# A change to a kernel

A Trainium2 kernel in raw Bass. Each change is traced through the code before it is run; then its result is given, and at the end why.

## The inputs

The reference program's inputs, by name, type and shape:

~~~text
dense_ctx: float32 [1024, 16]
ids: int32 [1024, 32]
tbl_0: float32 [12500, 16]
tbl_1: float32 [125000, 16]
tbl_2: float32 [12500, 16]
tbl_3: float32 [12500, 16]
tbl_4: float32 [1000, 16]
tbl_5: float32 [1250, 16]
tbl_6: float32 [1250, 16]
tbl_7: float32 [1250, 16]
tbl_8: float32 [125000, 16]
tbl_9: float32 [1250, 16]
tbl_10: float32 [1250, 16]
tbl_11: float32 [1250, 16]
tbl_12: float32 [1000, 16]
tbl_13: float32 [1000, 16]
tbl_14: float32 [12500, 16]
tbl_15: float32 [1000, 16]
tbl_16: float32 [1000, 16]
tbl_17: float32 [125000, 16]
tbl_18: float32 [1000, 16]
tbl_19: float32 [1000, 16]
tbl_20: float32 [12500, 16]
tbl_21: float32 [12500, 16]
tbl_22: float32 [1250, 16]
tbl_23: float32 [1250, 16]
tbl_24: float32 [1000, 16]
tbl_25: float32 [12500, 16]
tbl_26: float32 [125000, 16]
tbl_27: float32 [12500, 16]
tbl_28: float32 [12500, 16]
tbl_29: float32 [1000, 16]
tbl_30: float32 [1000, 16]
tbl_31: float32 [125000, 16]
W_top1: float32 [208, 512]
b_top1: float32 [512]
W_top2: float32 [512, 256]
b_top2: float32 [256]
W_top3: float32 [256, 1]
L0_rec_W0: float32 [32, 32, 64]
L0_rec_W1: float32 [32, 64, 64]
L0_rec_W2: float32 [32, 64, 64]
~~~

## The kernel

This version passes the check below.

~~~python
from contextlib import ExitStack
import concourse.bass as bass
from concourse import mybir
F32 = mybir.dt.float32
I32 = mybir.dt.int32
ALU = mybir.AluOpType
ACT = mybir.ActivationFunctionType
AX_X = mybir.AxisListType.X
P = 128
BATCH = 1024
FIELDS = 32
DIM = 16
HK = 64
LAYERS = 3
THREADS = 2
ROWS = 32
COLS = ROWS * DIM
UNITS = BATCH // (THREADS * ROWS)
TILES = BATCH // P
STEPS = FIELDS // 2
B_GATHER = P // FIELDS
GATHERS = ROWS // B_GATHER
Q = P // FIELDS
Q_APART = STEPS // 2
KEPT = 2 * FIELDS + Q_APART
BLOCK = 4
BLOCKS = STEPS // BLOCK
FIRST_STEP = {1: 0, 2: 2 * BLOCK}
DOUBLES = STEPS // 2
AHEAD = 2
SUM_TILES = 4
L0_STEPS = SUM_TILES + 1
PARTNER, PARTNER_APART = 4, 12
BY_PRODUCTS = frozenset((0, j) for j in range(4, 16, 2))
DVE_RING = 10
WARM_UP = 16
UNIT_SLOTS = 2 * STEPS + L0_STEPS
DELTA = 20
L2_SLOT = STEPS + L0_STEPS
LEAD = 5
SPLIT_BEGIN, SPLIT_PACE, SPLIT_L2 = DELTA - 15.5, 0.66, DELTA - 4
H1, H2 = 512, 256
REST = HK + DIM
MLP_CHUNKS = ((0, 512), (512, 384), (896, 128))
MLP_PARTS = [(layer, j) for layer, width in ((1, H1), (2, H2)) for j in range(width // HK)] + [(3, 0)]
MLP_STEPS = {1: 2, 2: H1 // P, 3: H2 // P}
MLP_LOADS = 16 * 6
def begin(c, j):
    return DELTA * c + UNIT_SLOTS * j
def split(c, j, layer):
    return (c, j) == (0, 0) and layer < 2
def sum_slot(c, j):
    if j < 0:
        return (-6, SPLIT_BEGIN + 4)[c]
    if j == 0:
        return begin(c, 0) + (20, 10)[c]
    return begin(c, j) + (10 if (c, j) == (0, 1) else 4)
def l0_slot(c, j):
    if j < 0:
        return (-L0_STEPS, SPLIT_L2 - 1.1)[c]
    return begin(c, j) + (26 if (c, j) == (0, 0) else STEPS)
def evac0_slot(c, j):
    if j < 0:
        return (-0.2, begin(1, 0) - 0.2)[c]
    return begin(c, j) + (32 if (c, j) == (0, 0) else 29)
def step_slot(c, j, layer, i):
    at = begin(c, j)
    if split(c, j, layer):
        return at + SPLIT_BEGIN + SPLIT_PACE * i
    if (c, j, layer) == (0, 0, 2):
        return at + SPLIT_L2 + i + (L0_STEPS if i >= 10 else 0)
    return at + (layer - 1) * L2_SLOT + i
def pool_doubles(c, j, layer):
    if j == 0 and layer == 1:
        return ()
    if j + AHEAD >= UNITS:
        return {1: (3, 6), 2: (3, 7)}[layer]
    return {1: (6,), 2: ((3, 7), (3, 7) if (0, j) in BY_PRODUCTS else (5,))[c]}[layer]
def by_pool(c, j, layer, i):
    return i // 2 in pool_doubles(c, j, layer)
def dve_positions(c, j, layer):
    return [i for i in range(STEPS) if not by_pool(c, j, layer, i)]
def dve_before(c, j, layer, i=0):
    whole = sum(len(dve_positions(c, n, l)) for n in range(j) for l in (1, 2))
    if layer == 2:
        whole += len(dve_positions(c, j, 1))
    return whole + sum(n < i for n in dve_positions(c, j, layer))
def pool_before(c, j, layer, i=0):
    whole = sum(len(pool_doubles(c, n, l)) for n in range(j) for l in (1, 2))
    if layer == 2:
        whole += len(pool_doubles(c, j, 1))
    return whole + sum(2 * d < i for d in pool_doubles(c, j, layer))
def dve_groups(c, j, layer):
    return [(i, 2) for i in range(0, STEPS, 2) if not by_pool(c, j, layer, i)]
def pairs_slot(c, j):
    return begin(c, j) + 6
def squares_before(c, j):
    return sum(1 if (d, n) in BY_PRODUCTS else 3 for n in range(j + 1) for d in range(THREADS) if (n, d) < (j, c))
def sums_before(c, j):
    return sum(4 * ((d, n) not in BY_PRODUCTS) for n in range(j + 1) for d in range(THREADS) if (n, d) < (j, c))
def products_before(c, j):
    return sum((c, n) in BY_PRODUCTS for n in range(j))
def squares_of_sums(c, j):
    return 0 if (c, j) in BY_PRODUCTS else squares_before(c, j) + 1
def mlp_plan():
    first = [begin(c, UNITS - 1) + STEPS for c in range(THREADS)]
    last = [begin(c, UNITS) for c in range(THREADS)]
    layer1, layer2 = range(H1 // HK), range(H1 // HK, (H1 + H2) // HK)
    end = len(MLP_PARTS) - 1
    runs = [(0, first[0], [(0, i) for i in layer1[0:2]]),
            (1, first[1], [(0, i) for i in layer1[2:4]]),
            (0, last[0], [(0, i) for i in layer1[4:8]] + [(0, i) for i in layer2[0:2]]),
            (0, last[1], [(0, layer2[2])] + [(1, i) for i in layer1[0::2]] + [(2, i) for i in layer1[0::2]]
             + [(1, i) for i in layer2[0::2]] + [(0, end)] + [(2, i) for i in layer2[0::2]] + [(1, end), (2, end)]),
            (1, last[1], [(0, layer2[3])] + [(1, i) for i in layer1[1::2]] + [(2, i) for i in layer1[1::2]]
             + [(1, i) for i in layer2[1::2]] + [(2, i) for i in layer2[1::2]])]
    plan = []
    for half, at, parts in runs:
        for n, i in parts:
            steps = MLP_STEPS[MLP_PARTS[i][0]]
            one = MLP_CHUNKS[n][1] / COLS
            plan.append((at, one, half, n, i))
            at += steps * one
    return sorted(plan)
def mlp_done_order():
    ends = [(at + one * (MLP_STEPS[MLP_PARTS[i][0]] - 1), at, n, i, half) for at, one, half, n, i in mlp_plan()]
    return [(end + 1.2, n, i, half) for end, at, n, i, half in sorted(ends)]
def in_order(works):
    return [work[1:] for work in sorted(works, key=lambda work: work[0])]
def units():
    return [(c, j) for j in range(UNITS) for c in range(THREADS)]
def pe_order():
    works = []
    for c, j in [(c, -1) for c in range(THREADS)] + units():
        at = begin(c, j)
        if j >= 0:
            works += [(step_slot(c, j, layer, i), "step", c, j, layer, i) for layer in (1, 2) for i in range(STEPS)]
        if j + 1 < UNITS:
            if (c, j + 1) not in BY_PRODUCTS:
                works.append((sum_slot(c, j) + 0.5, "sums", c, j + 1, 0, 0))
            works += [(l0_slot(c, j) + i, "layer0", c, j + 1, 0, i) for i in range(L0_STEPS)]
    for number, (at, one, half, n, i) in enumerate(mlp_plan()):
        works += [(at + one * k, "mlp", number, half, n, i, k) for k in range(MLP_STEPS[MLP_PARTS[i][0]])]
    return in_order(works)
def z_slot(layer, tile):
    j = 2 * tile + 1
    return {0: evac0_slot(1, j - 1) + 4, 1: begin(1, j) + STEPS + 5, 2: begin(1, j + 1) + 2}[layer]
def act_order():
    works = []
    for c, j in [(c, -1) for c in range(THREADS)] + units():
        at = begin(c, j)
        if j >= 0:
            works.append((SPLIT_L2 - 1.1 if (c, j) == (0, 0) else at + STEPS, "finish", 1, c, j))
            works.append((at + UNIT_SLOTS, "finish", 2, c, j))
        if j + 1 < UNITS:
            works.append((sum_slot(c, j) + 1.5, "squares", 0, c, j + 1))
            works.append((evac0_slot(c, j), "finish", 0, c, j + 1))
    works += [(z_slot(layer, tile) + 1, "place", layer, tile, 0) for layer in range(LAYERS) for tile in range(TILES)]
    works += [(at, "mlp", half, n, i) for at, n, i, half in mlp_done_order()]
    return in_order(works)
def dve_order():
    works = []
    for c, j in units():
        at = begin(c, j)
        works += [(step_slot(c, j, 1, i) - LEAD, "product", c, j, 1, i, width) for i, width in dve_groups(c, j, 1)]
        earliest = SPLIT_L2 - 2 if (c, j) == (0, 0) else at + STEPS + 2.5
        works += [(max(step_slot(c, j, 2, i) - LEAD, earliest + i / 100), "product", c, j, 2, i, width)
                  for i, width in dve_groups(c, j, 2)]
        if (c, j + 1) in BY_PRODUCTS:
            works.append((pairs_slot(c, j), "pairs", c, j + 1, 0, 0, 0))
    works += [(z_slot(layer, tile), "sum", layer, tile, 0, 0, 0) for layer in range(LAYERS) for tile in range(TILES)]
    return in_order(works)
def pool_order():
    works = []
    for c, j in units():
        at = begin(c, j)
        works += [(at + 2 * d - 5, "product", c, j, 1, d) for d in pool_doubles(c, j, 1)]
        works += [(max(step_slot(c, j, 2, 2 * d) - 5, SPLIT_L2 + 1 if (c, j) == (0, 0) else at + 20), "product", c, j, 2, d)
                  for d in pool_doubles(c, j, 2)]
        if j + AHEAD < UNITS:
            first, pace = ((SPLIT_L2 + 2, 1.6), (SPLIT_L2 + 14, 1.9))[c] if j == 0 else (at - 3, 3.7)
            works += [(first + pace * e, "gather", c, j + AHEAD, 0, e) for e in range(GATHERS)]
    return in_order(works)
def sp_order():
    works = []
    for c, j in units():
        at = begin(c, j)
        if j + 1 < UNITS:
            works.append((at + 22, "block", c, j + 1, 2))
            works.append((at + 26, "block", c, j + 1, 3))
        if j + 2 < UNITS:
            works.append((at + 28, "stage", c, j + 2, 0))
            works.append((at + 30, "block", c, j + 2, 0))
            if (c, j + 2) in BY_PRODUCTS:
                works.append((at + 32, "partners", c, j + 2, 0))
            works.append((at + 34, "block", c, j + 2, 1))
    works.append((begin(0, UNITS - 1) + 1, "mlp", 0, 0, 0))
    return in_order(works)
def cin_tower(nc, dense_ctx, ids, base, table, w_top1, b_top1, w_top2, b_top2, w_top3,
              w0_ab, w0_ba, w0_diag, w0_near, w0_far, in_pair, of_field, w1, w2, ident, out):
    with ExitStack() as ctx:
        def sb(name, shape, dt=F32):
            return ctx.enter_context(nc.sbuf_tensor(name, shape, dt))
        def psum(name, shape):
            return ctx.enter_context(nc.psum_tensor(name, shape, F32))
        def sem(name):
            return ctx.enter_context(nc.semaphore(name))
        def sems(name):
            return [sem(f"{name}{c}") for c in range(THREADS)]
        x0_rows = nc.dram_tensor("x0_rows", (THREADS * UNITS * KEPT, COLS), F32, kind="Internal").ap()
        x0_wide = sb("x0_wide", [P, THREADS, 6, BLOCK * COLS])
        dve_ring = sb("dve_ring", [P, THREADS, DVE_RING, COLS])
        pool_ring = sb("pool_ring", [P, THREADS, 2, COLS])
        gathered = sb("gathered", [P, THREADS, 2, GATHERS * DIM])
        pair_squares = sb("pair_squares", [P, THREADS, SUM_TILES, COLS])
        own_squares = sb("own_squares", [P, THREADS, COLS])
        x_sb = sb("x_sb", [P, 2, THREADS, COLS])
        layer_out = sb("layer_out", [P, LAYERS, 2, COLS])
        z_half = sb("z_half", [P, LAYERS, 2, ROWS])
        features = sb("features", [P, 2, BATCH])
        w0_sb = sb("w0_sb", [P, SUM_TILES, HK])
        w0d_sb = sb("w0d_sb", [P, HK])
        w0p_sb = sb("w0p_sb", [P, SUM_TILES, HK])
        w0p_diag = sb("w0p_diag", [P, HK])
        in_pair_sb = sb("in_pair_sb", [P, P])
        w_sb = [sb(f"w_sb{l}", [P, STEPS, HK]) for l in (1, 2)]
        ident_sb = sb("ident_sb", [P, P])
        idx = sb("idx", [P, THREADS * UNITS, GATHERS], I32)
        base_sb = sb("base_sb", [P, GATHERS], I32)
        acc = [psum(f"acc{i}", [P, COLS]) for i in range(2)]
        sums_ps = psum("sums_ps", [P, 2, COLS])
        x_ps = psum("x_ps", [P, 4, COLS])
        BANK = {(2, 0): 0, (1, 1): 1, (2, 1): 2, (1, 0): 3}
        w0b_sb = pool_ring[:, 0, 0, 0:SUM_TILES * HK].rearrange("p (t k) -> p t k", k=HK)
        of_field_sb = pool_ring[:, 0, 1, :].rearrange("p (t n) -> p t n", n=P)
        w0f_sb = pool_ring[:, 1, 1, 0:SUM_TILES * HK].rearrange("p (t k) -> p t k", k=HK)
        dense = pool_ring[:, 1, 0, 0:TILES * DIM].rearrange("p (t f) -> p t f", f=DIM)
        free0 = x0_wide[:, 0, 0:2, :].rearrange("p a n -> p (a n)")
        taken = [0]
        def mlp(n, rows=P):
            taken[0] += n
            return free0[0:rows, taken[0] - n:taken[0]]
        wt1 = mlp(2 * H1).rearrange("p (c j) -> p c j", c=2)
        wt2 = mlp(H1 // P * H2).rearrange("p (c j) -> p c j", j=H2)
        wt3 = mlp(H2 // P)
        b1 = mlp(H1 // HK)
        b2 = mlp(H2 // HK)
        y_sb = mlp(BATCH, 1)
        h1 = x0_wide[:, 1, 0:2, :].rearrange("p a (c n) -> p (a c) n", n=BATCH)
        h2 = pair_squares[:, 0].rearrange("p (c s) n -> p c (s n)", c=H2 // P)
        mlp_banks = [sums_ps[:, 0, :], sums_ps[:, 1, :], x_ps[:, BANK[1, 0], :], x_ps[:, BANK[2, 0], :]]
        mlp_starts = [(n, i) for _, _, _, n, i in mlp_plan()]
        mlp_ends = [(n, i) for _, n, i, _ in mlp_done_order()]
        def mlp_bank(n, i):
            return mlp_banks[mlp_starts.index((n, i)) % len(mlp_banks)]
        def mlp_count(n, i):
            return mlp_ends.index((n, i)) + 1
        weights = sem("weights")
        weights_b = sem("weights_b")
        pair_weights = sem("pair_weights")
        step_weights = sem("step_weights")
        w0_added = sem("w0_added")
        w0_halved = sem("w0_halved")
        w0_summed = sem("w0_summed")
        idx_loaded = sem("idx_loaded")
        idx_made = sem("idx_made")
        rows_gathered = [sems(f"rows_gathered{h}_") for h in range(2)]
        x0_staged = sems("x0_staged")
        near_loaded = sems("near_loaded")
        x0_loaded = [sems(f"x0_loaded{i}_") for i in range(6)]
        sums_made = sem("sums_made")
        squares_made = sem("squares_made")
        partners_loaded = sems("partners_loaded")
        partners_placed = sems("partners_placed")
        pairs_made = sems("pairs_made")
        dve_made = sems("dve_made")
        dve_used = sems("dve_used")
        pool_made = sems("pool_made")
        pool_used = sems("pool_used")
        layer0_done = sems("layer0_done")
        x_ps_made = {l: sems(f"x_ps_made{l}_") for l in (1, 2)}
        x_sb_made = {l: sems(f"x_sb_made{l}_") for l in (1, 2)}
        out_made = [sems(f"out_made{l}_") for l in range(LAYERS)]
        z_half_made = [sem(f"z_half_made{l}") for l in range(LAYERS)]
        z_made = [sem(f"z_made{l}") for l in range(LAYERS)]
        dense_loaded = sem("dense_loaded")
        mlp_loaded = sem("mlp_loaded")
        dense_turned = sem("dense_turned")
        dense_made = sem("dense_made")
        mlp_done = sem("mlp_done")
        hidden_made = sem("hidden_made")
        y_written = sem("y_written")
        def block_slot(j, block):
            return 2 * (j % 2) + block if block < 2 else 2 + block
        def block_loads(j, block):
            return 16 * (j + 1 if block >= 2 else j // 2 + 1)
        def wait_block(eng, c, j, block):
            eng.wait_ge(x0_loaded[block_slot(j, block)][c], block_loads(j, block))
        def wait_first_step(eng, c, j):
            eng.wait_ge(near_loaded[c], 16 * (j + 1))
        def wait_layer(eng, layer, c, j):
            if layer == 0:
                eng.wait_ge(layer0_done[c], j + 1)
            elif by_pool(c, j, layer, STEPS - 1):
                eng.wait_ge(pool_used[c], pool_before(c, j, layer, STEPS))
            else:
                eng.wait_ge(dve_used[c], dve_before(c, j, layer, STEPS))
        def step_at(layer, i):
            return (FIRST_STEP[layer] + i) % STEPS
        def x0_step(c, j, layer, i, width=1):
            t = step_at(layer, i)
            return x0_wide[:, c, block_slot(j, t // BLOCK), (t % BLOCK) * COLS:(t % BLOCK + width) * COLS]
        def partner_steps(c):
            return pair_squares[:, c, SUM_TILES - 1, :]
        def sum_banks(c, j):
            if (c, j) == (1, 0):
                return BANK[1, 1]
            return BANK[2, 0] if c == 0 and j != 1 else BANK[2, 1]
        def out_half(c):
            return slice(c * HK, (c + 1) * HK)
        def made_in(c, j, layer):
            if split(c, j, layer):
                first, second = slice(0, COLS // 2), slice(COLS // 2, COLS)
                return [(first, acc[0][out_half(0), first]), (second, acc[1][out_half(1), second])]
            return [(slice(0, COLS), acc[j % 2][out_half(c), :])]
        block = ctx.enter_context(nc.Block())
        @block.sync
        def _(sp):
            def rows_of(c, j):
                return x0_rows[(THREADS * j + c) * KEPT:(THREADS * j + c + 1) * KEPT, :]
            def stage(c, j):
                sp.wait_ge(rows_gathered[j % 2][c], 16 * GATHERS * (j // 2 + 1))
                rows, wide = rows_of(c, j), GATHERS * DIM
                sp.dma_start(bass.AP(rows.tensor, rows.offset, [[wide, P], [FIELDS * COLS, 2], [1, wide]]),
                             gathered[:, c, j % 2, :].unsqueeze(1).broadcast_to([P, 2, wide])).then_inc(x0_staged[c], 16)
                again = Q_APART * B_GATHER
                sp.dma_start(bass.AP(rows.tensor, rows.offset + 2 * FIELDS * COLS, [[wide, again], [1, wide]]),
                             gathered[0:again, c, j % 2, :]).then_inc(x0_staged[c], 16)
            def load_partners(c, j):
                rows = rows_of(c, j)
                sp.wait_ge(layer0_done[c], j)
                sp.dma_start(partner_steps(c),
                             bass.AP(rows.tensor, rows.offset + PARTNER * COLS,
                                     [[COLS, FIELDS], [PARTNER_APART * COLS, Q], [1, COLS]])).then_inc(partners_loaded[c], 16)
            def load_steps(c, j, t, n, done):
                rows = rows_of(c, j)
                src = bass.AP(rows.tensor, rows.offset + t * COLS,
                              [[COLS, FIELDS], [Q_APART * COLS, Q], [1, n * COLS]])
                sp.dma_start(x0_step(c, j, 1, t, n), src).then_inc(done, 16)
            def load_first_step(c, j):
                load_steps(c, j, 0, 1, near_loaded[c])
            def load_block(c, j, blk):
                first = 1 if blk == 0 else 0
                load_steps(c, j, blk * BLOCK + first, BLOCK - first, x0_loaded[block_slot(j, blk)][c])
            def block_read(c, j, blk):
                last = (BLOCK * blk - FIRST_STEP[2]) % STEPS + BLOCK
                sp.wait_ge(dve_made[c], dve_before(c, j, 2, last))
                if pool_before(c, j, 2, last):
                    sp.wait_ge(pool_made[c], pool_before(c, j, 2, last))
            sp.dma_start(idx[:], ids).then_inc(idx_loaded, 16)
            sp.dma_start(base_sb[:], base).then_inc(idx_loaded, 16)
            sp.dma_start(dense, dense_ctx.rearrange("(t p) f -> p t f", p=P)).then_inc(dense_loaded, 16)
            sp.dma_start(ident_sb[:], ident).then_inc(weights, 16)
            sp.dma_start(w0_sb[:], w0_ab).then_inc(weights_b, 16)
            sp.dma_start(w0b_sb, w0_ba).then_inc(weights_b, 16)
            sp.dma_start(of_field_sb, of_field).then_inc(weights, 16)
            sp.dma_start(w0d_sb[:], w0_diag).then_inc(weights, 16)
            sp.dma_start(in_pair_sb[:], in_pair).then_inc(weights, 16)
            sp.dma_start(w_sb[0][:], w1).then_inc(step_weights, 16)
            sp.dma_start(w_sb[1][:], w2).then_inc(step_weights, 16)
            sp.dma_start(w0p_sb[:], w0_near).then_inc(pair_weights, 16)
            sp.dma_start(w0f_sb, w0_far).then_inc(pair_weights, 16)
            sp.dma_start(w0p_diag[:], w0_diag).then_inc(pair_weights, 16)
            stage(0, 0)
            sp.wait_ge(x0_staged[0], 32)
            load_first_step(0, 0)
            load_block(0, 0, 0)
            load_block(0, 0, 1)
            load_block(0, 0, 2)
            stage(1, 0)
            sp.wait_ge(x0_staged[1], 32)
            load_first_step(1, 0)
            load_block(0, 0, 3)
            load_block(1, 0, 0)
            load_block(1, 0, 1)
            stage(0, 1)
            sp.wait_ge(x0_staged[0], 64)
            load_first_step(0, 1)
            load_block(1, 0, 2)
            load_block(1, 0, 3)
            stage(1, 1)
            sp.wait_ge(x0_staged[1], 64)
            load_first_step(1, 1)
            load_block(0, 1, 0)
            load_block(0, 1, 1)
            load_block(1, 1, 0)
            load_block(1, 1, 1)
            for work, c, j, blk in in_order_of_sp:
                if work == "stage":
                    stage(c, j)
                elif work == "partners":
                    load_partners(c, j)
                elif work == "block":
                    if blk < 2:
                        block_read(c, j - 2, blk)
                        if blk == 0:
                            sp.wait_ge(x0_staged[c], 32 * (j + 1))
                            load_first_step(c, j)
                    else:
                        block_read(c, j - 1, blk)
                    load_block(c, j, blk)
                else:
                    block_read(0, UNITS - 2, 1)
                    sp.dma_start(wt1[:, 0, :], w_top1[0:P, :]).then_inc(mlp_loaded, 16)
                    sp.dma_start(wt1[0:REST, 1, :], w_top1[P:, :]).then_inc(mlp_loaded, 16)
                    sp.dma_start(wt2, w_top2.rearrange("(c p) j -> p c j", p=P)).then_inc(mlp_loaded, 16)
                    sp.dma_start(wt3, w_top3).then_inc(mlp_loaded, 16)
                    sp.dma_start(b1, b_top1).then_inc(mlp_loaded, 16)
                    sp.dma_start(b2, b_top2).then_inc(mlp_loaded, 16)
            for n, (first, rows) in enumerate(MLP_CHUNKS):
                sp.wait_ge(hidden_made, mlp_count(n, len(MLP_PARTS) - 1))
                sp.dma_start(out[first:first + rows, :].rearrange("n a -> a n"),
                             y_sb[:, first:first + rows]).then_inc(y_written, 16)
            sp.wait_ge(y_written, 16 * len(MLP_CHUNKS))
        @block.gpsimd
        def _(pool):
            def gather(c, j, e):
                if e == 0 and j >= 2:
                    pool.wait_ge(x0_staged[c], 32 * (j - 1))
                unit = THREADS * j + c
                pool.indirect_dma_start(
                    gathered[:, c, j % 2, e * DIM:(e + 1) * DIM], None, table,
                    bass.IndirectOffsetOnAxis(ap=idx[:, unit, e:e + 1], axis=0)).then_inc(rows_gathered[j % 2][c], 16)
            def product(c, j, layer, d):
                if d == pool_doubles(c, j, layer)[0]:
                    pool.wait_ge(x_sb_made[layer][c], 2 * (j + 1))
                if layer == 1:
                    wait_block(pool, c, j, 2 * d // BLOCK)
                n = pool_before(c, j, layer, 2 * d)
                if n:
                    pool.wait_ge(pool_used[c], n)
                nc.gpsimd.tensor_tensor(
                    pool_ring[:, c], x0_step(c, j, layer, 2 * d, 2).rearrange("p (s n) -> p s n", n=COLS),
                    x_sb[:, layer - 1, c, :].unsqueeze(1).broadcast_to([P, 2, COLS]),
                    ALU.mult).then_inc(pool_made[c], 1)
            pool.wait_ge(idx_loaded, 32)
            nc.gpsimd.tensor_tensor(idx[:, 0, :], idx[:, 0, :], base_sb[:], ALU.add).then_inc(idx_made, 1)
            pool.wait_ge(idx_made, 1)
            for e in range(GATHERS):
                gather(0, 0, e)
            rest = base_sb[:].unsqueeze(1).broadcast_to([P, THREADS * UNITS - 1, GATHERS])
            nc.gpsimd.tensor_tensor(idx[:, 1:, :], idx[:, 1:, :], rest, ALU.add).then_inc(idx_made, 1)
            pool.wait_ge(idx_made, 2)
            for c, j in ((1, 0), (0, 1), (1, 1)):
                for e in range(GATHERS):
                    gather(c, j, e)
            pool.wait_ge(w0_summed, 1)
            pool.wait_ge(w0_added, 2)
            for work, c, j, layer, i in in_order_of_pool:
                if work == "gather":
                    gather(c, j, i)
                else:
                    product(c, j, layer, i)
        @block.scalar
        def _(act):
            def squares(c, j):
                if (c, j) in BY_PRODUCTS:
                    act.wait_ge(partners_loaded[c], 16 * (products_before(c, j) + 1))
                    act.wait_ge(squares_made, squares_before(c, j))
                    nc.scalar.copy(sums_ps[:, 0, :], partner_steps(c)).then_inc(partners_placed[c], 1)
                    act.wait_ge(layer0_done[c], j)
                else:
                    act.wait_ge(sums_made, sums_before(c, j) + 4)
                    bank = sum_banks(c, j)
                    nc.scalar.activation(pair_squares[:, c, 0:2, :], x_ps[:, bank:bank + 2, :],
                                         ACT.Square).then_inc(squares_made, 1)
                    nc.scalar.activation(pair_squares[:, c, 2:4, :], sums_ps[:], ACT.Square).then_inc(squares_made, 1)
                wait_first_step(act, c, j)
                nc.scalar.activation(own_squares[:, c, :], x0_step(c, j, 1, 0), ACT.Square,
                                     scale=Q ** -0.5).then_inc(squares_made, 1)
            def finish(layer, c, j):
                h, tile = j % 2, j // 2
                wait_layer(act, layer, c, j)
                if layer == 0 and c == 0 and j > 0 and squares_of_sums(1, j):
                    act.wait_ge(squares_made, squares_of_sums(1, j))
                if layer == 0 and c == 1 and 0 < j < UNITS - 1 and squares_of_sums(0, j + 1):
                    act.wait_ge(squares_made, squares_of_sums(0, j + 1))
                if layer == 1 and j < UNITS - 1 and (c, j) != (0, 0) and squares_of_sums(c, j + 1):
                    act.wait_ge(squares_made, squares_of_sums(c, j + 1))
                if layer < 2:
                    for half in range(2):
                        for cols, part in made_in(c, j, layer):
                            done = nc.scalar.activation(x_ps[out_half(half), BANK[layer + 1, c], cols], part, ACT.Relu)
                        done.then_inc(x_ps_made[layer + 1][c], 1)
                if tile > 0:
                    act.wait_ge(z_half_made[layer], tile)
                for cols, part in made_in(c, j, layer):
                    done = nc.scalar.activation(layer_out[out_half(c), layer, h, cols], part, ACT.Relu)
                done.then_inc(out_made[layer][c], 1)
                if layer < 2:
                    act.wait_ge(out_made[layer][c], j + 1)
                    for half in range(2):
                        nc.scalar.copy(x_sb[out_half(half), layer, c, :],
                                       layer_out[out_half(c), layer, h, :]).then_inc(x_sb_made[layer + 1][c], 1)
            def place(layer, tile):
                act.wait_ge(z_half_made[layer], tile + 1)
                rows = slice(HK, P) if layer == 1 else slice(0, HK)
                to = features[rows, layer // 2, tile * P:(tile + 1) * P].rearrange("k (h c r) -> k h c r", h=2, c=2)
                for c in range(THREADS):
                    nc.scalar.copy(to[:, :, c, :], z_half[out_half(c), layer, :, :]).then_inc(z_made[layer], 1)
            def hidden(half, n, i):
                (layer, j), (first, rows) = MLP_PARTS[i], MLP_CHUNKS[n]
                act.wait_ge(mlp_done, mlp_count(n, i))
                bank = mlp_bank(n, i)
                if layer == 3:
                    nc.scalar.copy(y_sb[:, first:first + rows], bank[0:1, 0:rows]).then_inc(hidden_made, 1)
                else:
                    bias, dst = ((b1, h1), (b2, h2))[layer - 1]
                    nc.scalar.activation(dst[out_half(j % 2), j // 2, first:first + rows], bank[out_half(half), 0:rows],
                                         ACT.Relu, bias=bias[out_half(half), j:j + 1]).then_inc(hidden_made, 1)
            act.wait_ge(w0_added, 1)
            nc.scalar.mul(w0_sb[:], w0_sb[:], 0.5).then_inc(w0_halved, 1)
            act.wait_ge(dense_turned, 1)
            for h in range(2):
                nc.scalar.copy(features[HK:REST, 1, h * COLS:(h + 1) * COLS], sums_ps[0:DIM, h, :]).then_inc(dense_made, 1)
            for work, *at in in_order_of_act:
                if work == "squares":
                    squares(*at[1:])
                elif work == "finish":
                    finish(*at)
                elif work == "place":
                    place(*at[:2])
                else:
                    hidden(*at)
        @block.vector
        def _(dve):
            def product(c, j, layer, i, width):
                if i == dve_groups(c, j, layer)[0][0]:
                    dve.wait_ge(x_ps_made[layer][c], 2 * (j + 1))
                if layer == 1 and (i % BLOCK == 0 or by_pool(c, j, layer, i - 1)):
                    wait_block(dve, c, j, i // BLOCK)
                    if i == 0:
                        wait_first_step(dve, c, j)
                n = dve_before(c, j, layer, i)
                if n + width > DVE_RING:
                    dve.wait_ge(dve_used[c], n + width - DVE_RING)
                slot = n % DVE_RING
                nc.vector.tensor_tensor(
                    dve_ring[:, c, slot:slot + width, :],
                    x0_step(c, j, layer, i, width).rearrange("p (s n) -> p s n", n=COLS),
                    x_ps[:, BANK[layer, c], :].unsqueeze(1).broadcast_to([P, width, COLS]),
                    ALU.mult).then_inc(dve_made[c], width)
            def pairs(c, j):
                wait_first_step(dve, c, j)
                wait_block(dve, c, j, 0)
                dve.wait_ge(partners_placed[c], products_before(c, j) + 1)
                dve.wait_ge(layer0_done[c], j)
                nc.vector.tensor_tensor(
                    pair_squares[:, c],
                    x0_step(c, j, 1, 0, SUM_TILES).rearrange("p (s n) -> p s n", n=COLS),
                    sums_ps[:, 0, :].unsqueeze(1).broadcast_to([P, SUM_TILES, COLS]),
                    ALU.mult).then_inc(pairs_made[c], 1)
            def sum_over_d(layer, tile):
                for c in range(THREADS):
                    dve.wait_ge(out_made[layer][c], 2 * tile + 2)
                if tile > 0:
                    dve.wait_ge(z_made[layer], 2 * tile)
                nc.vector.tensor_reduce(z_half[:, layer].rearrange("p h r -> p (h r)"),
                                        layer_out[:, layer].rearrange("p h (r d) -> p (h r) d", d=DIM),
                                        AX_X, ALU.add).then_inc(z_half_made[layer], 1)
            dve.wait_ge(weights_b, 32)
            nc.vector.tensor_tensor(w0_sb[:], w0_sb[:], w0b_sb, ALU.add).then_inc(w0_added, 1)
            dve.wait_ge(dense_made, 2)
            dve.wait_ge(w0_summed, 1)
            nc.vector.tensor_tensor(w0d_sb[:], w0d_sb[:], sums_ps[:, 0, 0:HK], ALU.subtract).then_inc(w0_added, 1)
            dve.wait_ge(pair_weights, 48)
            nc.vector.tensor_tensor(w0p_sb[:], w0p_sb[:], w0f_sb, ALU.add).then_inc(w0_added, 1)
            for work, c, j, layer, i, width in in_order_of_dve:
                if work == "product":
                    product(c, j, layer, i, width)
                elif work == "pairs":
                    pairs(c, j)
                else:
                    sum_over_d(c, j)
        @block.tensor
        def _(pe):
            def sums(c, j):
                wait_first_step(pe, c, j)
                if squares_before(c, j):
                    pe.wait_ge(squares_made, squares_before(c, j))
                for d in range(THREADS):
                    if products_before(d, j + (d < c)):
                        pe.wait_ge(pairs_made[d], products_before(d, j + (d < c)))
                if c == 0 and j > 1:
                    pe.wait_ge(dve_made[0], dve_before(0, j - 1, 1))
                    pe.wait_ge(dve_made[1], dve_before(1, j - 2, 2))
                if c == 1 and j > 0 or (c, j) == (0, 1):
                    pe.wait_ge(dve_made[0], dve_before(0, j - 1, 2))
                    if j > 1:
                        pe.wait_ge(dve_made[1], dve_before(1, j - 1, 1))
                bank = sum_banks(c, j)
                for q in range(SUM_TILES):
                    to = x_ps[:, bank + q, :] if q < 2 else sums_ps[:, q - 2, :]
                    rows = slice(q * FIELDS, (q + 1) * FIELDS)
                    nc.tensor.matmul(to, in_pair_sb[rows, :], x0_step(c, j, 1, 0)[rows, :],
                                     start=True, stop=True).then_inc(sums_made, 1)
            def accumulate(c, j, layer, w, x, first, last):
                for cols, part in made_in(c, j, layer):
                    done = nc.tensor.matmul(part, w, x[:, cols], start=first, stop=last)
                return done
            def layer0(c, j, i):
                if i == 0 and j > 1:
                    pe.wait_ge(out_made[2][c], j - 1)
                if i == 0 and (c, j) == (1, 1):
                    pe.wait_ge(out_made[1][0], 1)
                by_products = (c, j) in BY_PRODUCTS
                if by_products and i == 0:
                    pe.wait_ge(pairs_made[c], products_before(c, j) + 1)
                if by_products and i == SUM_TILES:
                    pe.wait_ge(squares_made, squares_before(c, j) + 1)
                if not by_products and i != 1:
                    pe.wait_ge(squares_made, squares_before(c, j) + (1, 0, 2, 2, 3)[i])
                if i < SUM_TILES:
                    w = (w0p_sb if by_products else w0_sb)[:, i, :]
                    accumulate(c, j, 0, w, pair_squares[:, c, i, :], i == 0, False)
                else:
                    w = w0p_diag if by_products else w0d_sb
                    accumulate(c, j, 0, w[:], own_squares[:, c, :], False, True).then_inc(layer0_done[c], 1)
            def step(c, j, layer, i):
                if i == 0:
                    pe.wait_ge(out_made[layer - 1][c], j + 1)
                if (c, j, layer, i) == (0, 0, 1, 0):
                    pe.wait_ge(step_weights, 32)
                w = w_sb[layer - 1][:, step_at(layer, i), :]
                first, last = i == 0, i == STEPS - 1
                if by_pool(c, j, layer, i):
                    if i % 2 == 0:
                        pe.wait_ge(pool_made[c], pool_before(c, j, layer, i) + 1)
                    done = accumulate(c, j, layer, w, pool_ring[:, c, i % 2, :], first, last)
                    if i % 2:
                        done.then_inc(pool_used[c], 1)
                else:
                    at, width = [group for group in dve_groups(c, j, layer) if group[0] <= i][-1]
                    n = dve_before(c, j, layer, at)
                    if i == at:
                        pe.wait_ge(dve_made[c], n + width)
                    done = accumulate(c, j, layer, w, dve_ring[:, c, n % DVE_RING + i - at, :], first, last)
                    if i == at + width - 1:
                        done.then_inc(dve_used[c], width)
            def mlp_step(number, half, n, i, k):
                (layer, j), (first, rows) = MLP_PARTS[i], MLP_CHUNKS[n]
                cols, w_cols = slice(first, first + rows), slice(j * HK, (j + 1) * HK)
                bank = mlp_bank(n, i)[out_half(half), 0:rows]
                if number == 0 and k == 0:
                    pe.wait_ge(mlp_loaded, MLP_LOADS)
                    pe.wait_ge(squares_made, squares_before(0, UNITS))
                    pe.wait_ge(dve_made[1], dve_before(1, UNITS - 2, 2, STEPS))
                    pe.wait_ge(pool_made[1], pool_before(1, UNITS - 2, 2, STEPS))
                    pe.wait_ge(dve_made[0], dve_before(0, UNITS - 1, 2))
                if number == len(mlp_banks) - 1 and k == 0:
                    pe.wait_ge(dve_made[0], dve_before(0, UNITS - 1, 2, STEPS))
                if number >= len(mlp_banks) and k == 0:
                    pe.wait_ge(hidden_made, mlp_count(*mlp_starts[number - len(mlp_banks)]))
                if layer == 1:
                    if k == 0:
                        for l in range(LAYERS):
                            pe.wait_ge(z_made[l], 2 * (first + rows) // P)
                    rows_in = slice(0, REST if k else P)
                    w, x = wt1[rows_in, k, w_cols], features[rows_in, k, cols]
                elif layer == 2:
                    for before in (2 * k, 2 * k + 1):
                        pe.wait_ge(hidden_made, mlp_count(n, MLP_PARTS.index((1, before))))
                    w, x = wt2[:, k, w_cols], h1[:, k, cols]
                else:
                    for before in (2 * k, 2 * k + 1):
                        pe.wait_ge(hidden_made, mlp_count(n, MLP_PARTS.index((2, before))))
                    w, x, bank = wt3[:, k:k + 1], h2[:, k, cols], bank[0:1, :]
                done = nc.tensor.matmul(bank, w, x, start=(k == 0), stop=(k == MLP_STEPS[layer] - 1))
                if k == MLP_STEPS[layer] - 1:
                    done.then_inc(mlp_done, 1)
            pe.wait_ge(dense_loaded, 16)
            pe.wait_ge(weights, 16 * 4)
            for t in range(TILES):
                last = nc.tensor.matmul(sums_ps[0:DIM, t // 4, t % 4 * P:(t % 4 + 1) * P],
                                        dense[:, t, :], ident_sb[:], start=True, stop=True)
            last.then_inc(dense_turned, 1)
            pe.wait_ge(w0_halved, 1)
            pe.wait_ge(dense_made, 2)
            for t in range(SUM_TILES):
                last = nc.tensor.matmul(sums_ps[:, 0, 0:HK], of_field_sb[:, t, :], w0_sb[:, t, :],
                                        start=(t == 0), stop=(t == SUM_TILES - 1))
            last.then_inc(w0_summed, 1)
            pe.wait_ge(rows_gathered[0][0], 16 * GATHERS)
            for _ in range(WARM_UP):
                nc.tensor.matmul(acc[1][:, 0:P], ident_sb[:], ident_sb[:], start=True, stop=True)
            pe.wait_ge(w0_added, 3)
            for work, *at in in_order_of_pe:
                if work == "sums":
                    sums(*at[:2])
                elif work == "layer0":
                    layer0(at[0], at[1], at[3])
                elif work == "step":
                    step(*at)
                else:
                    mlp_step(*at)
in_order_of_pe, in_order_of_act, in_order_of_dve = pe_order(), act_order(), dve_order()
in_order_of_pool, in_order_of_sp = pool_order(), sp_order()
def kernel(**inputs):
    import numpy as np
    import concourse.bacc as bacc
    from concourse.bass_utils import run_bass_kernel_spmd
    w0 = np.asarray(inputs["L0_rec_W0"])
    p, step = np.meshgrid(np.arange(P), np.arange(STEPS), indexing="ij")
    field_at = (p // Q + step + Q_APART * (p % Q)) % FIELDS
    field = field_at[:, 0]
    a, b = np.triu_indices(FIELDS, 1)
    slot = np.arange(len(a))
    arrays = {"w0_diag": w0[field, field], "ident": np.eye(P, dtype=np.float32)}
    for name, values in (("w0_ab", w0[a, b]), ("w0_ba", w0[b, a])):
        tiles = np.zeros((P, SUM_TILES, HK), np.float32)
        tiles[slot % P, slot // P] = values
        arrays[name] = tiles
    m, t, q = np.meshgrid(np.arange(FIELDS), np.arange(SUM_TILES), np.arange(Q), indexing="ij")
    near, far = (m + Q_APART * q + t) % FIELDS, (m + PARTNER + PARTNER_APART * q) % FIELDS
    twice = ((far - near) % FIELDS == FIELDS // 2) & (near > far)
    for name, (first, second) in (("w0_near", (near, far)), ("w0_far", (far, near))):
        tiles = np.where(twice[..., None], np.float32(0), w0[first, second])
        arrays[name] = tiles.transpose(0, 2, 1, 3).reshape(P, SUM_TILES, HK)
    arrays["of_field"] = np.zeros((P, SUM_TILES, P), np.float32)
    arrays["of_field"][slot % P, slot // P] = (a[:, None] == field) | (b[:, None] == field)
    arrays["in_pair"] = np.concatenate([arrays["of_field"][:, q, q * FIELDS:(q + 1) * FIELDS].T for q in range(Q)])
    for name in ("b_top1", "b_top2"):
        arrays[name] = np.tile(np.asarray(inputs[name]).reshape(-1, HK).T, (2, 1))
    arrays["W_top3"] = np.asarray(inputs["W_top3"]).reshape(-1, P).T
    for name in ["dense_ctx", "W_top1", "W_top2"]:
        arrays[name] = np.asarray(inputs[name])
    tables = [np.asarray(inputs[f"tbl_{f}"]) for f in range(FIELDS)]
    arrays["table"] = np.concatenate(tables)
    starts = np.concatenate([[0], np.cumsum([len(rows) for rows in tables])[:-1]]).astype(np.int32)
    arrays["base"] = np.repeat(np.repeat(starts, B_GATHER)[:, None], GATHERS, axis=1)
    ids = np.asarray(inputs["ids"]).reshape(THREADS * UNITS, B_GATHER, GATHERS, FIELDS)
    arrays["ids"] = ids.transpose(3, 1, 0, 2).reshape(P, THREADS * UNITS, GATHERS)
    for layer in (1, 2):
        arrays[f"w{layer}"] = np.asarray(inputs[f"L0_rec_W{layer}"])[field_at, p % HK]
    nc = bacc.Bacc("TRN2", target_bir_lowering=False, num_devices=1)
    ap, feed = {}, {}
    for name, value in arrays.items():
        feed[f"in_{name}"] = np.ascontiguousarray(value)
        ap[name] = nc.dram_tensor(f"in_{name}", value.shape, mybir.dt.from_np(value.dtype), kind="ExternalInput").ap()
    out = nc.dram_tensor("out_y", (BATCH, 1), F32, kind="ExternalOutput").ap()
    cin_tower(nc, ap["dense_ctx"], ap["ids"], ap["base"], ap["table"], ap["W_top1"], ap["b_top1"],
              ap["W_top2"], ap["b_top2"], ap["W_top3"], ap["w0_ab"], ap["w0_ba"], ap["w0_diag"], ap["w0_near"], ap["w0_far"],
              ap["in_pair"], ap["of_field"],
              ap["w1"], ap["w2"], ap["ident"], out)
    result = run_bass_kernel_spmd(nc, [feed], core_ids=[0])
    return result.results[0]["out_y"]
~~~

## The check

Each version is built for the chip and then run in the instruction-level simulator with its race detector on. The run must end, and the outputs must be finite and agree with the reference within bounds. A version can fail by a data race, a semaphore race, a deadlock, NaN or inf, wrong values, a read of memory that it has not written, or a refusal by the build. The simulator fills memory that was never written with NaN and refuses most reads of bytes that still belong to an earlier tile.

## Change 1, to the kernel above

~~~diff
--- before.py
+++ after.py
@@ -111,9 +111,9 @@
             (1, first[1], [(0, i) for i in layer1[2:4]]),
             (0, last[0], [(0, i) for i in layer1[4:8]] + [(0, i) for i in layer2[0:2]]),
             (0, last[1], [(0, layer2[2])] + [(1, i) for i in layer1[0::2]] + [(2, i) for i in layer1[0::2]]
-             + [(1, i) for i in layer2[0::2]] + [(0, end)] + [(2, i) for i in layer2[0::2]] + [(1, end), (2, end)]),
-            (1, last[1], [(0, layer2[3])] + [(1, i) for i in layer1[1::2]] + [(2, i) for i in layer1[1::2]]
-             + [(1, i) for i in layer2[1::2]] + [(2, i) for i in layer2[1::2]])]
+             + [(1, i) for i in layer2[0::2]] + [(2, i) for i in layer2[0::2]] + [(1, end)]),
+            (1, last[1], [(0, layer2[3])] + [(1, i) for i in layer1[1::2]] + [(0, end)] + [(2, i) for i in layer1[1::2]]
+             + [(1, i) for i in layer2[1::2]] + [(2, i) for i in layer2[1::2]] + [(2, end)])]
     plan = []
     for half, at, parts in runs:
         for n, i in parts:
@@ -242,7 +242,7 @@
             return free0[0:rows, taken[0] - n:taken[0]]
         wt1 = mlp(2 * H1).rearrange("p (c j) -> p c j", c=2)
         wt2 = mlp(H1 // P * H2).rearrange("p (c j) -> p c j", j=H2)
-        wt3 = mlp(H2 // P)
+        wt3 = mlp(H2 // P * HK).rearrange("p (c k) -> p c k", k=HK)
         b1 = mlp(H1 // HK)
         b2 = mlp(H2 // HK)
         y_sb = mlp(BATCH, 1)
@@ -513,7 +513,7 @@
                 act.wait_ge(mlp_done, mlp_count(n, i))
                 bank = mlp_bank(n, i)
                 if layer == 3:
-                    nc.scalar.copy(y_sb[:, first:first + rows], bank[0:1, 0:rows]).then_inc(hidden_made, 1)
+                    nc.scalar.copy(y_sb[:, first:first + rows], bank[half * HK:half * HK + 1, 0:rows]).then_inc(hidden_made, 1)
                 else:
                     bias, dst = ((b1, h1), (b2, h2))[layer - 1]
                     nc.scalar.activation(dst[out_half(j % 2), j // 2, first:first + rows], bank[out_half(half), 0:rows],
@@ -674,7 +674,7 @@
                 else:
                     for before in (2 * k, 2 * k + 1):
                         pe.wait_ge(hidden_made, mlp_count(n, MLP_PARTS.index((2, before))))
-                    w, x, bank = wt3[:, k:k + 1], h2[:, k, cols], bank[0:1, :]
+                    w, x = wt3[:, k, :], h2[:, k, cols]
                 done = nc.tensor.matmul(bank, w, x, start=(k == 0), stop=(k == MLP_STEPS[layer] - 1))
                 if k == MLP_STEPS[layer] - 1:
                     done.then_inc(mlp_done, 1)
@@ -731,7 +731,8 @@
     arrays["in_pair"] = np.concatenate([arrays["of_field"][:, q, q * FIELDS:(q + 1) * FIELDS].T for q in range(Q)])
     for name in ("b_top1", "b_top2"):
         arrays[name] = np.tile(np.asarray(inputs[name]).reshape(-1, HK).T, (2, 1))
-    arrays["W_top3"] = np.asarray(inputs["W_top3"]).reshape(-1, P).T
+    arrays["W_top3"] = np.zeros((P, H2 // P, HK), np.float32)
+    arrays["W_top3"][:, :, 0] = np.asarray(inputs["W_top3"]).reshape(-1, P).T
     for name in ["dense_ctx", "W_top1", "W_top2"]:
         arrays[name] = np.asarray(inputs[name])
     tables = [np.asarray(inputs[f"tbl_{f}"]) for f in range(FIELDS)]
~~~

### Trace

1. The diff, hunk by hunk.
- `mlp_plan`: `(0, end)` moves from the half-0 run to the half-1 run, after chunk 1's odd layer-1 parts. `(2, end)` moves to the end of the half-1 run, and `(1, end)` ends the half-0 run. This alters the part numbers, the four-bank rotation and the `mlp_done`/`hidden_made` counts.
- `wt3`: from `[P, 2]` to `[P, 2, 64]` inside `free0`; `b1`, `b2` and `y_sb` shift.
- `hidden`, layer 3: reads partition `half * HK` of the bank.
- `mlp_step`, layer 3: the stationary operand is `wt3[:, k, :]`, and the output is all 64 partitions of the half.
- Host: `W_top3` becomes `[128, 2, 64]`, zero except column 0.

2. Space in `free0`. It holds 2 * 4 * 512 = 4096 elements. The takes are wt1 1024, wt2 4*256 = 1024, wt3 128, b1 8, b2 4 and y 1024, in all 3212, so it fits. wt3 occupies 2048..2175, inside block slot 1. Is that slot free? `block_read(0, UNITS - 2, 1)` waits for last = (4-8)%16+4 = 16, so for every layer-2 product of unit (0,14). `y_sb` at 2188..3211 lies in the same slot. ACT writes it only after `mlp_done`, which follows PE's wait on `mlp_loaded`.

3. Load shapes. `wt3` and `w_top3` are both [128, 2, 64]. There are still six DMAs of 16, so `MLP_LOADS` = 96 matches.

4. Operands. `wt3[:, k, :]` is [128, 64], `h2[:, k, cols]` is [128, rows], and the output is 64 partitions by at most 512 fp32, one bank. For half 1 the output starts at partition 64, a legal column position. ACT then reads `bank[64:65, 0:rows]` into partition 0 of `y_sb`. Row 0 of the product carries the real column of W_top3, and the other 63 rows are zeros that nobody reads. The value is right, and both operands are legal.

5. Half agreement. `mlp_plan` carries `half` to both `mlp_step` and, through `mlp_done_order`, `hidden`. Both therefore use the same partitions.

6. Times in the plan. UNIT_SLOTS = 37, so `last` = [592, 612] and `first` = [571, 591]. Chunk widths give `one` = 1, 0.75, 0.25. Part indices are 0..7 for layer 1 (2 steps), 8..11 for layer 2 (4 steps) and 12 for the end (2 steps). From 612:
- half 0: (0,10) 612; (1,0) 616, (1,2) 617.5, (1,4) 619, (1,6) 620.5; (2,0) 622, (2,2) 622.5, (2,4) 623, (2,6) 623.5; (1,8) 624, (1,10) 627; (2,8) 630, (2,10) 631; (1,12) 632.
- half 1: (0,11) 612; (1,1) 616, (1,3) 617.5, (1,5) 619, (1,7) 620.5; (0,12) 622; (2,1) 624, (2,3) 624.5, (2,5) 625, (2,7) 625.5; (1,9) 626, (1,11) 629; (2,9) 632, (2,11) 633; (2,12) 634.

The two halves used to start matching parts together. Now half 1 is 2 slots behind from 624 on.

7. Numbers by `sorted(plan)`. 0..9 are the chunk-0 parts: (0,0) 571, (0,1) 573, (0,2) 591, (0,4) 592, (0,3) 593, (0,5) 594, (0,6) 596, (0,7) 598, (0,8) 600, (0,9) 604. Then:
- 10, 11: (0,10), (0,11)
- 12..19: (1,0)..(1,7)
- 20 (2,0) at 622 with one 0.25; 21 (0,12) at 622 with one 1
- 22 (2,2), 23 (2,4), 24 (2,6)
- 25 (2,1) at 624 with one 0.25; 26 (1,8) at 624 with one 0.75
- 27 (2,3), 28 (2,5), 29 (2,7), 30 (1,9) at 626, 31 (1,10) at 627
- 32 (1,11), 33 (2,8), 34 (2,10), 35 (2,9), 36 (1,12), 37 (2,11), 38 (2,12).

That makes 39 = 3 * 13 parts.

8. Bank reuse. From number 4 on, at k = 0, `pe.wait_ge(hidden_made, mlp_count(*mlp_starts[number - len(mlp_banks)]))` waits for the part four numbers earlier. Is that part's last matmul always issued earlier on PE?
- First trips: 4 at 593 waits for 0, whose last step is 572. 7 at 598 waits for 3, last step 593.
- Middle: 14 at 617.5 waits for 10, last step 615. 24 at 623.5 waits for 20, last step 622.25. 25 at 624 waits for 21, the moved (0,12), last step 623. All are earlier.
- 30 is (1,9) and waits for 26, which is (1,8). Its steps sit at 624, 624.75, 625.5 and 626.25. Number 30's k = 0 sits at 626, before 626.25.

9. Can the count be reached without (1,8)? Parts 0..25 and 27..29 end before 626.25; the latest of them is (2,7) at 625.75. (1,9) ends at 628.25. So `mlp_count(1, 8)` = 30, and only 29 parts can have raised `hidden_made` by then. ACT also walks the same order: `hidden(…, 1, 8)` waits `mlp_done` >= 30, and `mlp_done` comes only from the last matmul of a part. PE stands at the first matmul of (1,9) waiting for 30, while the matmul that would give the 30th increment lies behind it in PE's own program. The Trainium skill's tensor engine page says matmuls stay in program order and only LDWEIGHTS is pulled ahead, so nothing frees this.

10. Would the old plan meet this? There (1,8) and (1,9) both start together, and the part four later starts after both end. The desynchronised halves, with four short chunk-2 parts between, create the new overlap.

11. Remaining places. (0,12) needs the counts of (0,8)..(0,11), whose last steps are by 615, so that waits on earlier work. Order at ties: at 615, (0,10) precedes (0,11) both in `mlp_plan` and in `mlp_done_order`, so increments match counts. Before the stall, each bank gets a new part only after its former reader finished, so no conflict between PE and ACT on a bank arises. SP would send chunk 0's output, then wait for chunk 1's count for ever.

12. Weighing. The wider layer-3 operand, the layout and the reads are sound. The rotation wait at number 30 cannot be met on any schedule, and no earlier race or wrong read was found. The forecast is that PE, then ACT and SP, stop for ever in the MLP tail: a deadlock.

Verdict before the run: it deadlocks (chance of passing: 2 in 100).

### Result

The version deadlocked.

~~~text
DeadlockException: Deadlock detected!
simulate(): machine quiescent with 15 timeline(s) still parked — deadlock:
  Core 0: ACT waits for PE, PE waits for ACT.
  Core 0: ACT is stuck at I-2639 (Activation, kernel.py:519): mlp_done (Sem171) is 29 and must be >= 30. PE I-6253 (Matmult, ker
~~~

## Trying a fix

Steps 8 and 9 found this fault: ACT I-2639 at `mlp_done` 29, needing 30, is `hidden` for (1,8), while PE stands at the first matmul of (1,9). PE's entry is cut after I-6253. The early `(0, end)` in half 1 sets it off.

~~~diff
--- before.py
+++ after.py
@@ -113,6 +113,6 @@
             (0, last[1], [(0, layer2[2])] + [(1, i) for i in layer1[0::2]] + [(2, i) for i in layer1[0::2]]
              + [(1, i) for i in layer2[0::2]] + [(2, i) for i in layer2[0::2]] + [(1, end)]),
-            (1, last[1], [(0, layer2[3])] + [(1, i) for i in layer1[1::2]] + [(0, end)] + [(2, i) for i in layer1[1::2]]
-             + [(1, i) for i in layer2[1::2]] + [(2, i) for i in layer2[1::2]] + [(2, end)])]
+            (1, last[1], [(0, layer2[3])] + [(1, i) for i in layer1[1::2]] + [(2, i) for i in layer1[1::2]]
+             + [(1, i) for i in layer2[1::2]] + [(2, i) for i in layer2[1::2]] + [(0, end), (2, end)])]
     plan = []
     for half, at, parts in runs:
~~~

The halves match until 632; then (1,12) is number 36, (0,12) 37 and (2,12) 38, waiting for parts ended by 630.75, 630.75 and 631.75. The old plan also tied (2,9) with (1,12) at 632.75, in opposite orders in `sorted(plan)` and `mlp_done_order`; (2,9) now starts at 630, so the counts agree. `(0, end)` stays in half 1. The risk left is the untested 64-wide layer-3 output and its read at partition 64. Chance of passing: 93 in 100.

The patched version passed the check.

The run confirms that the MLP tail ends and that the 64-wide layer-3 output and its read at partition 64 give right values; the patched version was not run on a chip. The patch cures the fault. It gives up the early place: (0,12) starts at 632, not 622, and its count, 38, delays the first store. "The old plan also tied" holds for the failing version; before change 1, (1,12) started at 634.

## Why change 1 failed

The rule comes from the code: a wait must not precede, on one queue, an instruction that must run before it can be met, here through ACT's own wait on `mlp_done`. The Trainium skill's tensor engine page keeps matmuls in program order, so a chip would hang too (not run). Before the change, (1,8) and (1,9) were numbers 28 and 29, both at 624, and number 32 started at 630, after (1,8)'s last slot at 626.25.

The trace in hindsight. The trace's forecast was right, by the real cause; steps 7 to 9 decided it. Step 11 is false in "so increments match counts". At 632.75, (2,9) and (1,12) tie. `mlp_plan` puts (2,9) first, number 35 against 36, but `mlp_done_order` puts (1,12) first, with counts 36 and 37. ACT's wait for (1,12) could be met by (2,9)'s increment. The deadlock comes before this, so no run shows it. The patched version removes this tie by starting (2,9) at 630, but leaves the two tie-breaks unlike. Step 11 tested the tie at 615 only. Step 10 miscounts: three chunk-2 parts, numbers 27 to 29, lie between (1,8) and (1,9), since (2,1) is number 25. Step 6 is too wide in "used to start matching parts together": before change 1, (2,8) started at 632 and (2,9) at 630. Neither of these two slips touches the verdict.

To carry over. When parts are reordered in a generated schedule with rotating banks, recompute for each part whether the last instruction of the part it waits for is issued earlier on the same queue, and whether every tie is broken alike in the issue order and the count order.
